# A change to a kernel

A Trainium2 kernel in raw Bass for eight cores. Each change is traced through the code before it is run; then its result is given, and at the end why.

## The inputs

From the reference program:

~~~python
kernel_name = 'mk_recurrent_d1_jaxref_1024_19e06c'
def setup_inputs(seed: int = 0):
    np.random.seed(seed)
    _w = jnp.asarray
    def _L0_attn_setup():
        import jax, jax.numpy as jnp
        import numpy as np
        EMBED_DIM = 1024
        NUM_HEADS = 16
        CONTEXT = 250
        MAX_PERIOD = 10000.0
        HEAD_DIM = EMBED_DIM // NUM_HEADS
        def _apply_rope(q, k):
            B, H, T, D = q.shape
            ds = jnp.arange(D // 2, dtype=jnp.float32)
            freqs = jnp.exp(ds * (-np.log(MAX_PERIOD) * 2.0 / D))
            ts = jnp.arange(T, dtype=jnp.float32)
            ang = ts[:, None] * freqs[None, :]
            cos = jnp.cos(ang)
            sin = jnp.sin(ang)
            def rot(x):
                xr = x.reshape(B, H, T, D // 2, 2)
                xa, xb = (xr[..., 0], xr[..., 1])
                ya = xa * cos - xb * sin
                yb = xa * sin + xb * cos
                return jnp.stack([ya, yb], axis=-1).reshape(B, H, T, D)
            return (rot(q), rot(k))
        key = jax.random.key(seed)
        k1, k2, k3 = jax.random.split(key, 3)
        B, T = (2, 2048)
        query = jax.random.normal(k1, (B, T, EMBED_DIM), jnp.float32)
        in_proj_w = jax.random.normal(k2, (3 * EMBED_DIM, EMBED_DIM), jnp.float32) * EMBED_DIM ** (-0.5)
        out_proj_w = jax.random.normal(k3, (EMBED_DIM, EMBED_DIM), jnp.float32) * EMBED_DIM ** (-0.5)
        return {'query': query, 'in_proj_w': in_proj_w, 'out_proj_w': out_proj_w}
    _L0_attn_in = _L0_attn_setup()
    def _L0_ffn_setup():
        import jax, jax.numpy as jnp
        import numpy as np
        import math
        D_IN = 1024
        FEATURES = (4096, 4096, 1024)
        BATCH, SEQ = (8, 2048)
        def _conn_dense(kernel_bool, x):
            w = jnp.where(kernel_bool, jnp.float32(1.0), jnp.float32(-1.0))
            return x @ w
        key = jax.random.key(seed)
        kx, kk0, kk1, kk2 = jax.random.split(key, 4)
        x = jax.random.normal(kx, (BATCH, SEQ, D_IN), dtype=jnp.float32)
        k0 = jax.random.randint(kk0, (2 * D_IN, FEATURES[0]), 0, 2).astype(jnp.bool_)
        k1 = jax.random.randint(kk1, (FEATURES[0], FEATURES[1]), 0, 2).astype(jnp.bool_)
        k2 = jax.random.randint(kk2, (FEATURES[1], FEATURES[2]), 0, 2).astype(jnp.bool_)
        s0 = jnp.asarray(1.0 / math.sqrt(2 * D_IN), dtype=jnp.float32)
        s1 = jnp.asarray(1.0 / math.sqrt(FEATURES[0]), dtype=jnp.float32)
        s2 = jnp.asarray(1.0 / math.sqrt(FEATURES[1]), dtype=jnp.float32)
        return {'x': x, 'k0': k0, 'k1': k1, 'k2': k2, 's0': s0, 's1': s1, 's2': s2}
    _L0_ffn_in = _L0_ffn_setup()
    _d = {
        "L0_attn_query": _L0_attn_in["query"],
        "L0_attn_in_proj_w": _L0_attn_in["in_proj_w"],
        "L0_attn_out_proj_w": _L0_attn_in["out_proj_w"],
        "L0_ffn_k0": _L0_ffn_in["k0"],
        "L0_ffn_k1": _L0_ffn_in["k1"],
        "L0_ffn_k2": _L0_ffn_in["k2"],
        "L0_ffn_s0": _L0_ffn_in["s0"],
        "L0_ffn_s1": _L0_ffn_in["s1"],
        "L0_ffn_s2": _L0_ffn_in["s2"],
    }
    _x0 = _d["L0_attn_query"]
    _d["L0_attn_query"] = jax.random.normal(jax.random.fold_in(jax.random.key(seed), 1), (8, 2048, 1024), dtype=_x0.dtype)
    del _x0
    return _d
~~~

## The kernel

This version passes the check below. Parts that the changes do not touch are left out, as marked.

~~~python
import numpy as np
import ml_dtypes
import concourse.bass as bass
import concourse.mybir as mybir
from concourse.bass_utils import run_bass_kernel_spmd
F32 = mybir.dt.float32
F16 = mybir.dt.float16
BF16 = mybir.dt.bfloat16
F8 = mybir.dt.float8e4
U8 = mybir.dt.uint8
U16 = mybir.dt.uint16
U32 = mybir.dt.uint32
# ... lines 13 to 16 left out
NB = 4
NEG_BIG = -1.0e30
H2_SCALE = 2.0 ** -10
F1_ORDER = [1, 6, 2, 7, 5, 4, 3]
F2_ORDER = [1, 2, 5, 6, 7, 4, 3]
QUAD = dict(a11=0, a21=1, a12=2, a22=3, s2=4, s3=5, s4=6)
LEFT = {1: "a11", 2: "a12", 3: "s4", 4: "a22", 5: "a21", 6: "s2", 7: "s3"}
# ... lines 24 to 34 stand in the diff
def out_tile(b, n):
    if b == 0:
        return n % 4, n // 4
    return [(0, 0), (1, 0), (2, 1), (3, 1), (2, 0), (3, 0), (0, 1), (1, 1)][n]
def build_nc():
    nc = bass.Bass("TRN2", target_bir_lowering=False, dynamic_dma_scratch_size=4096)
# ... lines 41 to 52 left out
    dw0 = nc.dram_tensor("w0s", [8, 128, 4096], U8, kind="Internal")
# ... lines 54 to 58 left out
    def at(name, shape, dtype, base, off):
        return nc.alloc_sbuf_tensor_at(name, shape, dtype, offset=nc.lookup_mloc(base).addr + off)
# ... lines 61 to 67 left out
    vv = [sbuf(f"v{i}", [128, 1024], BF16) for i in range(6)]
# ... lines 69 to 96 left out
    ps = [nc.alloc_psum_tensor(f"ps{i}", [128, 512], F32) for i in range(8)]
# ... lines 98 to 107 left out
    s_stage = [sem(f"dma_stage{i}") for i in range(4)]
    s_pst = [sem(f"dma_P_store{i}") for i in range(4)]
    s_dst = [sem(f"dma_D_store{i}") for i in range(4)]
# ... lines 111 to 125 left out
    p_qk = sem("pe_qk")
    p_v = sem("pe_v")
# ... lines 128 to 130 left out
    p_op = sem("pe_outproj")
# ... lines 132 to 138 left out
    a_cast = sem("act_cast")
    a_v = sem("act_v")
# ... lines 141 to 158 left out
    v_xn = sem("dve_ln_norm")
    v_d0 = sem("dve_D")
    v_conv = sem("dve_conv")
    v_x3 = sem("dve_X3")
# ... lines 163 to 171 left out
    v_rope = sem("dve_rope")
# ... lines 173 to 185 left out
    def f1_done(b, g, m):
        return 7 * wg(b, g) + F1_ORDER.index(m) + 1
    def f2_done(b, c, m):
        return 7 * wg2(b, 0) + 2 * F2_ORDER.index(m) + c + 1
# ... lines 190 to 218 left out
    def ring_tile(key):
        return ringF[ring[key][0]]
# ... lines 221 to 230 left out
    def wp_tile(kind, j):
        return j % 2 if kind == "qk" else 2 + j % 2
    def wp_row(kind, j):
        return {"qk": j, "v": 8 + j, "wo": 12 + j}[kind]
    q_count, p_stores, p_seen = {}, [0] * 4, {}
    q_loads = [0] * 4
    for b in range(NB):
# ... lines 238 to 248 stand in the diff
            if b:
                q_loads[t] += 1
# ... lines 251 to 258 stand in the diff
        return first[1] if g == 0 else ringP[2]
    def y_tile(g):
        return first[2] if g == 0 else ringP[3]
    def quad(h, name):
        return h[:, QUAD[name] * 4096:(QUAD[name] + 1) * 4096]
    def first_col(b, i):
# ... lines 265 to 269 left out
    def pt_done(b, s):
        c, h = divmod(s, 2)
        return s_pt[c % 2][h], 16 * (4 * b + c // 2 + 1)
    def ring_key_free(key):
        kind = key[0]
        if kind == "a":
            g = key[1]
            return [(p_f0, 4 * g + 4), (s_dst[g % 4], 16 * (g // 4 + 1))]
        if kind == "b":
            return [(v_d0, key[1] + 1)]
# ... lines 280 to 296 left out
    with nc.Block() as block:
        @block.sync
        def _(e):
            held = {}
            def load(key, src):
                slot, _n = ring[key]
                for s, val in held.get(slot, []):
# ... lines 304 to 306 left out
            def load_seq(n):
                key = ring_seq[n]
                if key[0] == "d":
                    if key[1] == 1:
                        e.wait_ge(s_dst[key[2] % 4], 16 * 2)
                    load(key, dw0.ap()[key[2]])
                elif key[0] == "f1":
                    _k, b, g, m = key
                    if m in RAW:
                        load(key, dk1.ap()[g, RAW[m]])
                    else:
                        load(key, dw1.ap()[g, TSUM[m]])
                else:
                    _k, b, m, i = key
                    if m in RAW:
                        load(key, dk2.ap()[RAW[m], i])
                    else:
                        load(key, dw2.ap()[TSUM[m], i])
            def load_r(g, qi):
                load(("r", g, qi), dk1.ap()[g, qi])
            def prob_transpose(b, s):
                c, h = divmod(s, 2)
# ... lines 329 to 333 left out
            def xn_transpose(t):
                e.wait_ge(v_xn, t + 1)
# ... lines 336 to 338 left out
            def load_q(b, kind, j):
                t = WO_TILE[j] if kind == "wo" else wp_tile(kind, j)
                if kind == "qk":
                    if j >= 2:
                        e.wait_ge(p_qk, 16 * b + 2 * (j - 2) + 2)
                    else:
                        e.wait_ge(p_op, 8 * b - (0 if j else 4 if b == 1 else 2))
                elif kind == "v":
                    if j >= 2:
                        e.wait_ge(p_v, 8 * b + 4)
                    else:
                        e.wait_ge(p_op, 8 * b - (0 if j else 4 if b == 1 else 2))
                elif t == 0:
                    e.wait_ge(p_qk, 16 * b + 14)
                elif t == 1:
                    e.wait_ge(p_qk, 16 * b + 16)
                else:
                    e.wait_ge(p_v, 8 * b + 8)
                if b == 1 or b == 2 and kind != "wo":
                    e.wait_ge(s_pst[t], 16 * p_seen[(b, kind, j)])
                if b == 2:
                    e.wait_ge(s_pst[t], 16 * p_stores[t])
                e.dma_start(ringP[t][:].bitcast(BF16), dwb.ap()[wp_row(kind, j)]).then_inc(s_Q[t], 16)
# ... lines 362 to 378 left out
            for g in range(2):
                for qi in (3, 1, 0, 2):
                    load_r(g, qi)
            k2_seq = list(K2_SLOT)
            k2_at = {43: [0], 47: [1], 48: [2], 49: [3], 50: [4], 54: [5], 55: [6], 56: [7]}
# ... lines 384 to 396 stand in the diff
                    g, pos = divmod(t, 7)
                    if b:
                        if t:
                            load_seq(base + 15 + t)
                    elif g < 8:
# ... lines 402 to 414 left out
                    if b == 0:
                        for i in k2_at.get(t, []):
                            load(("k2",) + k2_seq[i], dk2.ap()[k2_seq[i][0], k2_seq[i][1]])
                if b + 1 < NB:
                    load_tables(b + 1)
# ... lines 420 to 431 stand in the diff
                        e.wait_ge(s_t3[i], 16 * 4)
                        e.wait_ge(s_t4[i], 16 * 4)
                    e.wait_ge(s_w2, 16 * 6)
                    e.wait_ge(s_w2a, 16 * 2)
                else:
                    for pos in range(7):
                        if b + 1 < NB and pos == 5:
                            load_q(b + 1, "qk", 0)
                            load_q(b + 1, "v", 0)
                        if b + 1 < NB and pos == 6:
                            load_q(b + 1, "v", 1)
                            load_q(b + 1, "qk", 1)
                        for n in (base + 72 + 2 * pos, base + 73 + 2 * pos):
                            if n < len(ring_seq):
                                load_seq(n)
            for n in range(8):
                tt, fh = out_tile(NB - 1, n)
                e.wait_ge(v_out, 8 * (NB - 1) + n + 1)
                rows = slice((NB - 1) * 512 + tt * 128, (NB - 1) * 512 + (tt + 1) * 128)
# ... lines 451 to 453 left out
                e.wait_ge(s_fin[i], 16 * 2)
        @block.gpsimd
        def _(e):
            for i in range(2):
                e.memset(Pb[i][:], 0.0).then_inc(g_set, 1)
# ... lines 459 to 473 stand in the diff
                t = wp_tile(kind, j)
                e.wait_ge(a_cast, cast_no(b, n))
                e.dma_start(dwb.ap()[wp_row(kind, j)], ringP[t][:].bitcast(BF16)).then_inc(s_pst[t], 16)
            def store_t(g, which):
                if which == 0:
                    e.wait_ge(v_t1, g + 1)
                    e.dma_start(dw1.ap()[g, 0], ring_tile(("r", g, 1))[:]).then_inc(s_t1[g % 2], 16)
# ... lines 481 to 486 left out
                else:
                    e.wait_ge(a_t4, 2 * g + 2)
                    e.dma_start(dw1.ap()[g, 3], ring_tile(("r", g, 2))[:]).then_inc(s_t4[g % 2], 16)
            def load_x(t):
                if t > 4:
                    e.wait_ge(v_xn, t)
                e.dma_start(xb[:], dx.ap()[t * 128:(t + 1) * 128, :]).then_inc(s_x, 16)
            def load_wo(j):
                t = WO_TILE[j]
# ... lines 496 to 506 left out
                e.dma_start(ringP[t][:].bitcast(BF16), dwp.ap()[wp_row("wo", j)]).then_inc(s_P[t], 16)
            def store_w2(w, i):
                if w == 0:
                    e.wait_ge(v_w2, i + 1)
                    e.dma_start(dw2.ap()[0, i], ring_tile(("k2", 1, i))[:]).then_inc(s_w2a, 16)
# ... lines 512 to 518 left out
            def load_ob(b, n):
                tt, fh = out_tile(b, n)
# ... lines 521 to 529 left out
                rows = slice(b * 512 + tt * 128, b * 512 + (tt + 1) * 128)
                e.dma_start(ob[n % 4][:], dx.ap()[rows, fh * 512:fh * 512 + 512]).then_inc(s_ob[n % 4], 16)
            def store_out(b, n):
                tt, fh = out_tile(b, n)
                e.wait_ge(v_out, 8 * b + n + 1)
                rows = slice(b * 512 + tt * 128, b * 512 + (tt + 1) * 128)
                e.dma_start(dout.ap()[rows, fh * 512:fh * 512 + 512], ob[n % 4][:]).then_inc(s_out[n % 4], 16)
            e.dma_start(sc, dsc.ap()).then_inc(s_const, 16)
# ... lines 538 to 553 stand in the diff
            for g in range(8):
                if g == 0:
                    store_t(0, 0)
                if g == 7:
                    load_wo(0)
                store_t(g, 3)
# ... lines 560 to 562 left out
                    store_t(g + 1, 1)
                if g in (0, 2, 4):
                    load_x(5 + g // 2)
            for n in range(4):
                load_ob(0, n)
            for j in (1, 2, 3):
# ... lines 569 to 576 stand in the diff
                    if n < 2:
                        store_w2(0, n)
                        store_w2(2, n)
                    if n % 2:
                        store_w2(1, n // 2)
                        store_w2(3, n // 2)
                    j = n
                    t = WO_TILE[j]
                    e.wait_ge(s_P[t], 16)
# ... lines 586 to 596 stand in the diff
                        load_x(4 * (b + 1) + j)
                for n in range(4):
                    load_ob(b, n)
                for n in range(8):
                    if b + 1 < NB:
                        store_out(b, n)
# ... lines 603 to 605 left out
        def _(e):
# ... lines 607 to 610 left out
            def warm(count):
                for _i in range(count):
                    e.matmul(ps[5][:], Pb[0][:, 0:128], Pb[0][:, 0:512], start=True, stop=True)
            def ln_transposes(t):
                bk = 7 - t % 2
                e.wait_ge(v_xn, t + 1)
# ... lines 617 to 619 left out
                for c in range(8):
                    ins = e.transpose(ps[bk][:].bitcast(F16)[:, c * 128:(c + 1) * 128],
# ... lines 622 to 624 left out
            def f0_unit(b, g, u):
                k = 4 * g + u
                bk = k % 3
                wait_bank(bk)
                if b == 0:
                    key = ("a", g)
                    e.wait_ge(v_d0, g + 1)
                else:
                    key = ("d", b, g)
                    ring_wait(e, key)
                w = ring_tile(key)[:].bitcast(F8)
                for kc in range(8):
                    col = (u * 8 + kc) * 128
                    ins = e.matmul(ps[bk][:], w[:, col:col + 128], xn[:, kc * 512:kc * 512 + 512],
                                   start=kc == 0, stop=kc == 7)
                ins.then_inc(p_f0, 1)
                bank_free[bk] = (a_f0, 32 * b + k + 1)
            def wait_p(b, kind, j):
# ... lines 643 to 649 stand in the diff
                    e.wait_ge(s_Q[t], 16 * q_count[(b, kind, j)])
            def qk_unit(b, g, isk):
                bk = 3 + isk
                wait_bank(bk)
                wait_p(b, "qk", g)
                w = ringP[wp_tile("qk", g)][:].bitcast(BF16)
                for kc in range(8):
                    col = (isk * 8 + kc) * 128
                    ins = e.matmul(ps[bk][:], w[:, col:col + 128], xn[:, kc * 512:kc * 512 + 512],
                                   start=kc == 0, stop=kc == 7)
                ins.then_inc(p_qk, 1)
                bank_free[bk] = (v_rope, 16 * b + 2 * g + isk + 1)
            def v_unit(b, g):
                half, tt = divmod(g, 4)
                bk = 5 + g % 2
                wait_bank(bk)
                wait_p(b, "v", 2 * half)
                wait_p(b, "v", 2 * half + 1)
                for kc in range(8):
                    w = ringP[wp_tile("v", 2 * half + kc // 4)][:].bitcast(BF16)
                    ins = e.matmul(ps[bk][:], xn[:, kc * 512 + tt * 128:kc * 512 + tt * 128 + 128],
                                   w[:, kc % 4 * 512:kc % 4 * 512 + 512], start=kc == 0, stop=kc == 7)
                ins.then_inc(p_v, 1)
# ... lines 673 to 678 stand in the diff
                    f = first_col(b, i)
                    for hh in range(2):
                        bk = 3 + 2 * j + hh
                        wait_bank(bk)
                        o = hh * 64
                        ins = e.matmul(ps[bk][:, f:384],
                                       qT[o:o + 64, c * 512 + i * 128:c * 512 + i * 128 + 128],
                                       kT[o:o + 64, c * 768 + i * 128 + f:c * 768 + i * 128 + 384],
                                       start=True, stop=True)
# ... lines 688 to 693 stand in the diff
                for i in range(4):
                    f = first_col(b, i)
                    for o in range(f, 384, 128):
                        kt = 4 * b + i - 2 + o // 128
                        for hh in range(2):
                            h = 2 * c + hh
                            blk = (i * 2 + hh) * 384 + o
                            ins = e.matmul(ps[7][hh * 64:hh * 64 + 64, i * 128:(i + 1) * 128],
                                           vv[kt % 6][:, h * 64:h * 64 + 64],
# ... lines 703 to 705 left out
            def product(b, g, m):
                w_no = wg(b, g)
                if b == 0:
# ... lines 709 to 712 left out
                    w = {1: first[3] if g == 0 else ring_tile(("r", g, 0)), 2: y_tile(g), 3: ring_tile(("r", g, 3)),
                         4: ring_tile(("r", g, 2)), 5: ring_tile(("r", g, 1)), 6: x2_tile(g), 7: x3_tile(g)}[m]
                else:
# ... lines 716 to 720 left out
                    w = ring_tile(key)
# ... lines 722 to 740 left out
                for fc in range(2):
                    for kc in range(16):
                        col = (fc * 16 + kc) * 128
                        ins = e.matmul(ps[bk][:, fc * 256:fc * 256 + 256], w[:, col:col + 128],
# ... lines 745 to 754 left out
            def product2(b, c, m):
# ... lines 756 to 778 left out
                for kc in range(16):
# ... lines 780 to 785 left out
                    w = ring_tile(key)[:].bitcast(F8)
                    ins = e.matmul(ps[bk][:], a[:, kc * 256 + c * 128:kc * 256 + c * 128 + 128],
# ... lines 788 to 796 left out
            def plain2(n):
                tt, fh = out_tile(0, n)
                th, c = divmod(tt, 2)
                bk = n % 4
                wait_bank(bk)
                for kh in range(2):
# ... lines 803 to 809 left out
                    for kc in range(16):
                        ins = e.matmul(ps[bk][:], a[:, kc * 256 + c * 128:kc * 256 + c * 128 + 128],
# ... lines 812 to 815 left out
            def outproj(b, n):
                tt, fh = out_tile(b, n)
# ... lines 818 to 820 left out
                for j in (2 * fh, 2 * fh + 1):
                    wait_p(b, "wo", j)
                wait_bank(bk)
                for c in range(8):
                    w = ringP[WO_TILE[2 * fh + c // 4]][:].bitcast(BF16)
                    ins = e.matmul(ps[bk][:], qT[:, c * 512 + tt * 128:c * 512 + tt * 128 + 128],
                                   w[:, c % 4 * 512:c % 4 * 512 + 512], start=c == 0, stop=c == 7)
                ins.then_inc(p_op, 1)
# ... lines 829 to 833 left out
                ln_transposes(t)
                if t < 3:
                    warm(6)
            for b in range(NB):
                if b == 0:
# ... lines 839 to 860 stand in the diff
                    product(b, g, F1_ORDER[pos])
                if b == 0:
                    for n in range(8):
                        for k in OP_BEFORE0.get(n, []):
                            outproj(0, k)
                        plain2(n)
                    outproj(0, 7)
                else:
                    for k in range(14):
                        for n in OP_BEFORE.get(k, []):
# ... lines 871 to 873 left out
        def _(e):
# ... lines 875 to 880 left out
            def ln_evict(t):
                e.wait_ge(p_xT, t + 1)
                dst = xn[:].rearrange("p (c n) -> p c n", c=8)[:, :, t * 128:(t + 1) * 128]
                src = ps[7 - t % 2][:].bitcast(F16).rearrange("p (c n) -> p c n", c=8)
                e.copy(dst, src).then_inc(a_xT, 1)
# ... lines 886 to 896 stand in the diff
            def f0_evict(b, g, u):
                k = 4 * g + u
                kh, fc = divmod(u, 2)
                e.wait_ge(p_f0, 32 * b + k + 1)
                if b == 1 and k == 0:
                    e.wait_ge(s_w2, 16 * 6)
                dst = h1[:, 0:16384].rearrange("p (kh th kc n) -> p kh th kc n", kh=2, th=2, kc=16)[:, kh, :, 2 * g + fc]
                e.activation(dst, ps[k % 3][:].rearrange("p (th n) -> p th n", th=2), AF.Relu,
                             scale=sg[:, 0:1]).then_inc(a_f0, 1)
# ... lines 906 to 918 left out
            def av_evict(b, c):
                e.wait_ge(p_av, 8 * b + c + 1)
                e.copy(qT[:, c * 512:(c + 1) * 512], ps[7][:]).then_inc(a_av, 1)
            def h2_part(name, g):
                return quad(h2, name)[:, g * 512:(g + 1) * 512]
            def f1_evict(b, g, m):
                w_no = wg(b, g)
                par = w_no % 2
                if m == 1:
# ... lines 928 to 930 left out
                    e.copy(s1[par][:], ps[0][:]).then_inc(a_s1, 1)
                elif m == 2:
                    e.wait_ge(p_w, f1_done(b, g, 2))
                    e.activation(h2_part("a11", g), ps[0][:], AF.Relu, scale=sg[:, 1:2]).then_inc(a_c11, 1)
# ... lines 935 to 943 left out
            def t_cast(g, which, half):
                cols = slice(half * 2048, half * 2048 + 2048)
                if which == 2:
                    t, s, bias, scale = x2_tile(g), a_t2, 3.0, -2.0
                else:
                    t, s, bias, scale = ring_tile(("r", g, 2)), a_t4, -4.0, 2.0
                e.wait_ge(v_x4, g + 1)
                e.activation(t[:, cols].bitcast(F8), t[:, cols], AF.Copy, bias=bias, scale=scale,
                             saturate=False).then_inc(s, 1)
# ... lines 953 to 957 left out
                e.activation(gb[n % 2][:], src, AF.Silu, scale=fin[:]).then_inc(s, 1)
            e.wait_ge(g_set, 3)
            for t in range(4):
                ln_inv(t)
                if t:
# ... lines 963 to 988 stand in the diff
                    g, pos = divmod(t, 7)
                    s, r = divmod(t, 3)
                    if s < 16 and r < 2:
                        exps(b, s, r)
                    if t % 6 == 3 and t >= 9:
# ... lines 994 to 997 left out
                    if b == 0 and g < 8:
                        if pos < 2:
                            t_cast(g, 4, pos)
                        elif g + 1 < 8:
                            if pos in (4, 5):
                                t_cast(g + 1, 2, pos - 4)
                if b == 0:
                    for n in range(8):
                        e.wait_ge(p_pl, n + 1)
                        silu(0, n, ps[n % 4][:])
                        if n < 4:
                            i, w = divmod(n, 2)
# ... lines 1010 to 1013 left out
                else:
                    for k in range(14):
                        m, c = F2_ORDER[k // 2], k % 2
                        w_no = wg2(b, c)
                        if m == 1:
                            e.wait_ge(p_w, f2_done(b, c, 1))
                            e.wait_ge(a_r21, w_no - 1)
                            e.copy(s1[c][:], ps[3 * c][:]).then_inc(a_s1, 1)
                        elif m == 2:
                            e.wait_ge(p_w, f2_done(b, c, 2))
                            silu(b, c, ps[3 * c][:])
# ... lines 1025 to 1034 left out
        def _(e):
# ... lines 1036 to 1051 left out
            def ln_norm(t, buf):
# ... lines 1053 to 1064 left out
                e.tensor_scalar(dst[:], buf[:], lnst[:, o + 12:o + 13], lnst[:, o + 15:o + 16],
                                op0=ALU.subtract, op1=ALU.mult).then_inc(v_xn, 1)
            def diff(dst, plus2, minus, done):
                mark(e.tensor_tensor(dst.bitcast(U16), plus2.bitcast(U16), minus.bitcast(U16), op=ALU.subtract))
                settle()
                e.tensor_scalar(dst.bitcast(U32), dst.bitcast(U32), 6, None,
                                op0=ALU.logical_shift_left).then_inc(done, 1)
# ... lines 1072 to 1074 left out
            def conv0(g):
                ring_wait(e, ("a", g))
                ring_wait(e, ("b", g))
                a = ring_tile(("a", g))[:]
                b2 = ring_tile(("b", g))[:]
                or2(b2)
                diff(a, b2, a, v_d0)
            def signs(dst, src, done):
                e.tensor_scalar(dst, src, 7, 0xB8B8B8B8, op0=ALU.logical_shift_left,
                                op1=ALU.bitwise_xor).then_inc(done, 1)
            def conv(key):
# ... lines 1086 to 1088 left out
                w = ring_tile(key)[:].bitcast(U32)
                signs(w, w, v_conv)
            def wsum(g, q):
                r = [ring_tile(("r", g, qi))[:] for qi in range(4)]
                x3, x2, y = x3_tile(g)[:], x2_tile(g)[:], y_tile(g)[:]
                if q == 1:
                    ring_wait(e, ("r", g, 3))
                    ring_wait(e, ("r", g, 1))
                    if g == 0:
# ... lines 1098 to 1104 stand in the diff
                    or2(r[1])
                    e.tensor_tensor(x3.bitcast(U16), r[1].bitcast(U16), r[3].bitcast(U16),
                                    op=ALU.subtract).then_inc(v_x3, 1)
                elif q == 2:
                    ring_wait(e, ("r", g, 0))
                    if g == 0:
# ... lines 1111 to 1117 stand in the diff
                    e.wait_ge(v_x3, g + 1)
                    e.tensor_tensor(x2.bitcast(U16), x3.bitcast(U16), r[0].bitcast(U16),
                                    op=ALU.subtract).then_inc(v_x2, 1)
                    e.wait_ge(v_x2, g + 1)
                    e.tensor_scalar(x3.bitcast(U32), x3.bitcast(U32), 6, None,
                                    op0=ALU.logical_shift_left).then_inc(v_t3, 1)
                elif q == 3:
                    ring_wait(e, ("r", g, 2))
# ... lines 1126 to 1132 stand in the diff
                    e.wait_ge(v_y, g + 1)
                    e.tensor_tensor(r[2].bitcast(U16), r[2].bitcast(U16), x2.bitcast(U16),
                                    op=ALU.add).then_inc(v_x4, 1)
                elif q == 4:
                    diff(r[1], r[1], r[0], v_t1)
                elif q == 5:
                    if g == 0:
                        e.wait_ge(a_cast, 12)
# ... lines 1141 to 1146 left out
            def rope(b, g, isk):
                n = 16 * b + 2 * g + isk
                dst = kT[:, g * 768 + 256:g * 768 + 768] if isk else qT[:, g * 512:(g + 1) * 512]
                bank = ps[3 + isk]
                sw, tr = swp[n % 2], rtr[n % 2]
                e.wait_ge(p_qk, n + 1)
                if n >= 2:
                    e.wait_ge(v_rope, n - 1)
                mark(e.stream_shuffle(sw[:], bank[:], swmask))
                mark(e.tensor_mul(tr[:], bank[:], cosb[:]))
                e.wait_ge(v_own, own - 1)
                mark(e.tensor_mul(sw[:], sw[:], sinb[:]))
                settle()
                e.tensor_add(dst, tr[:], sw[:]).then_inc(v_rope, 1)
            def h1_sums(b, g):
                cols = slice(g * 512, (g + 1) * 512)
                a11, a21, a12, a22, t2, t3, t4 = [quad(h1, n)[:, cols]
                                                  for n in ("a11", "a21", "a12", "a22", "s2", "s3", "s4")]
                e.wait_ge(a_f0, 32 * b + 4 * g + 4)
                if b == 1 and g == 0:
                    e.wait_ge(s_w2, 16 * 6)
                mark(e.tensor_sub(t3, a11, a21))
                settle()
                mark(e.tensor_add(a21, a21, a22))
                settle()
                mark(e.tensor_sub(t2, a21, a11))
                settle()
                e.tensor_sub(t4, t2, a12).then_inc(v_h1, 1)
# ... lines 1175 to 1200 left out
            def combine(b, w_no, m, bk, done):
                par = w_no % 2
                e.wait_ge(p_w, done)
                if m == 6:
# ... lines 1205 to 1207 left out
                    e.tensor_add(s2[par][:], s1[par][:], ps[bk + 1][:]).then_inc(d_s2, 1)
                elif m == 7:
                    if w_no >= 2:
                        e.wait_ge(a_r22, w_no - 1)
                    e.tensor_add(s3[par][:], s1[par][:], ps[bk + 1][:]).then_inc(d_s3, 1)
                elif m == 5:
                    e.wait_ge(d_s3, w_no + 1)
                    e.tensor_sub(s3[par][:], s3[par][:], ps[bk + 2][:]).then_inc(d_c22, 1)
                elif m == 4:
                    e.tensor_add(s1[par][:], s1[par][:], ps[bk + 1][:]).then_inc(d_c21, 1)
                elif m == 3:
                    e.tensor_sub(s2[par][:], s2[par][:], ps[bk + 2][:]).then_inc(d_c12, 1)
            def rowmax(b, s, j):
# ... lines 1221 to 1225 left out
                for hh in range(2):
                    e.wait_ge(p_sc, 2 * n + hh + 1)
                    col = 2 * (n % 4) + hh
                    e.tensor_tensor_reduce(Tb[n % 2][:, hh * 384 + f:hh * 384 + 384], ps[3 + 2 * j + hh][:, f:384],
# ... lines 1230 to 1244 left out
            def finish(b, n):
# ... lines 1246 to 1248 left out
                e.wait_ge(p_op, gn + 1)
                e.tensor_mul(gb[n % 2][:], gb[n % 2][:], ps[6 + n % 2][:]).then_inc(v_mul, 1)
# ... lines 1251 to 1253 left out
            def w2_conv(j):
                qi, area, m = [(0, "a11", 1), (2, "a12", 2), (1, "s2", 6), (3, "s3", 7)][j]
                e.wait_ge(p_w, f1_done(0, 7, m))
                for i in range(2):
                    ring_wait(e, ("k2", qi, i))
                    ins = e.tensor_scalar(quad(h1, area)[:, i * 2048:(i + 1) * 2048].bitcast(U32),
                                          ring_tile(("k2", qi, i))[:].bitcast(U32), 7, 0xB8B8B8B8,
                                          op0=ALU.logical_shift_left, op1=ALU.bitwise_xor)
                ins.then_inc(v_w2c, 1)
            def w2_sums(i):
                r = [ring_tile(("k2", qi, i))[:] for qi in range(4)]
# ... lines 1265 to 1286 left out
            settle()
            mark(e.tensor_scalar(fin[:], sc[:, 2:3], sab[:, 1:2], sab[:, 0:1], op0=ALU.mult, op1=ALU.mult))
            settle()
            mark(e.tensor_scalar_mul(fin[:], fin[:], 4.0 / H2_SCALE))
            settle()
            e.tensor_scalar_mul(sg[:, 1:2], sg[:, 1:2], H2_SCALE).then_inc(v_scal, 1)
# ... lines 1293 to 1313 stand in the diff
                    for i in range(4):
                        e.wait_ge(s_out[i], 16 * 2 * b)
                for t in range(56):
                    g, pos = divmod(t, 7)
                    if t:
                        pg, pm = (t - 1) // 7, F1_ORDER[(t - 1) % 7]
                        if pm in (6, 7, 5, 4, 3):
                            combine(b, wg(b, pg), pm, 0, f1_done(b, pg, pm))
                    s, r = divmod(t, 3)
# ... lines 1323 to 1327 left out
                    if b == 0:
                        if t < 2:
                            wsum(0, 4 + 2 * t)
                        if g + 1 < 8 and pos:
                            wsum(g + 1, pos)
# ... lines 1333 to 1385 left out
def _prep(L0_attn_query, L0_attn_in_proj_w, L0_attn_out_proj_w,
# ... lines 1387 to 1392 left out
    wo = wout.reshape(2, 512, 2, 4, 128).transpose(0, 2, 4, 3, 1).reshape(4, 128, 2048)
    wp = np.ascontiguousarray(np.concatenate([wqk, wv, wo]))
# ... lines 1395 to 1429 left out
~~~

## The check

Each version is built for the chip and then run in the instruction-level simulator with its race detector on. The run must end, and the outputs must be finite and agree with the reference within bounds. A version can fail by a data race, a semaphore race, a deadlock, NaN or inf, wrong values, a read of memory that it has not written, or a refusal by the build. The simulator fills memory that was never written with NaN and refuses most reads of bytes that still belong to an earlier tile. The race detector takes semaphore waits and drains, with what follows from them, as order. Queue order serves between TensorE's matmuls and transposes, except in the row-tile case below; on another engine it does not order a compute instruction's write after an earlier compute instruction's read, whatever the distance. It also counts as data races, when nothing orders them, two engines on one PSUM bank and 32-partition quadrant, reads included; two matmuls from different row tiles of one tiling mode into one bank and quadrant; and two Pool instructions in which different Q7 cores both read or both write the same 16 partitions, the cores being counted from each operand's start partition. A wait on an engine's compute instruction covers its earlier compute instructions. Most reads of SBUF or PSUM bytes last written under another tensor's name are refused, padding included.

## Change 1, to the kernel above

~~~diff
--- before.py
+++ after.py
@@ -24,11 +24,13 @@
 BANK = {1: 0, 2: 0, 6: 1, 7: 1, 4: 1, 5: 2, 3: 2}
 RAW = {1: 0, 2: 2, 3: 3}
 TSUM = {5: 0, 6: 1, 7: 2, 4: 3}
-GROUP_ORDER = ["f f q f k f v".split()] * 7 + ["q k f f v f f".split()]
+FIRST_F = 8
+ROUND = "f q f k f v".split()
 LN_SLOT = [4, 17, 30, 43]
 WP_ORDER = [("qk", 0), ("v", 0), ("v", 1), ("qk", 1), ("qk", 2), ("qk", 3), ("qk", 4), ("v", 2), ("v", 3),
             ("qk", 5), ("qk", 6), ("qk", 7)]
-WP_CASTS = {0: 4, 1: 5, 2: 6, 3: 7, 4: 10, 5: 11, 6: 12, 7: 12}
+WP_CASTS = {-1: 3, 0: 4, 1: 5, 2: 6, 3: 7, 4: 10, 5: 11, 6: 12, 7: 12}
+KEPT0 = 8
 WO_TILE = [0, 2, 3, 1]
 OP_BEFORE = {2: [0], 3: [1], 7: [2], 8: [3], 10: [4], 11: [5], 12: [6], 13: [7]}
 OP_BEFORE0 = {2: [0, 1], 3: [2], 4: [3], 5: [4], 6: [5], 7: [6]}
@@ -238,11 +240,11 @@
         for n, (kind, j) in enumerate(WP_ORDER):
             t = wp_tile(kind, j)
             p_seen[(b, kind, j)] = p_stores[t]
-            if b >= 2 or b == 1 and n < 4:
+            if b >= 2 or b == 1 and n >= KEPT0:
                 q_loads[t] += 1
                 q_count[(b, kind, j)] = q_loads[t]
             else:
-                p_stores[t] += b == 1 or n < 4
+                p_stores[t] += b == 1 or n >= KEPT0
         for j in range(4):
             t = WO_TILE[j]
             p_seen[(b, "wo", j)] = p_stores[t]
@@ -251,8 +253,15 @@
                 q_count[(b, "wo", j)] = q_loads[t]
             else:
                 p_stores[t] += 1
+    seen0 = [p_seen[(0, "wo", WO_TILE.index(t))] for t in range(4)]
     def cast_no(b, n):
-        return n + 1 if b == 0 else 12 + n - 3
+        return 12 * b + n + 1
+    def phase_a():
+        f = 0
+        for r in range(-1, 8):
+            for kind in ROUND if r >= 0 else ["f"] * FIRST_F:
+                yield kind, r, f if kind == "f" else r
+                f += kind == "f"
     def x3_tile(g):
         return first[0] if g == 0 else ringP[g % 2]
     def x2_tile(g):
@@ -384,13 +393,17 @@
             for b in range(NB):
                 base = 78 * (b - 1)
                 if b:
-                    for g in range(8):
-                        load_seq(base + 8 + g)
-                        if b >= 2 and g < 6:
-                            load_q(b, "qk", g + 2)
-                            if g == 3:
+                    load_seq(base + 8)
+                    load_seq(base + 9)
+                    for r in range(8):
+                        if r in (1, 2, 3, 5, 6, 7):
+                            load_seq(base + 8 + [0, 2, 3, 4, 0, 5, 6, 7][r])
+                        if r == 3:
+                            if b >= 2:
                                 load_q(b, "v", 2)
-                                load_q(b, "v", 3)
+                            load_q(b, "v", 3)
+                        if b >= 2 and r < 6 or 3 <= r < 6:
+                            load_q(b, "qk", r + 2)
                     for j in range(4):
                         load_q(b, "wo", j)
                 for t in range(57):
@@ -420,12 +433,8 @@
                 if b == 0:
                     for n in range(4):
                         load_seq(n)
-                    load_q(1, "qk", 0)
-                    load_q(1, "v", 0)
                     for n in range(4, 8):
                         load_seq(n)
-                    load_q(1, "v", 1)
-                    load_q(1, "qk", 1)
                     e.wait_ge(s_t2, 16 * 8)
                     for i in range(2):
                         e.wait_ge(s_t1[i], 16 * 4)
@@ -459,15 +468,12 @@
             e.memset(eps[:], 1e-5).then_inc(g_set, 1)
             def load_stage(b, n):
                 kind, j = WP_ORDER[n]
-                if b == 0:
-                    if n >= 4:
-                        e.wait_ge(a_cast, n - 3)
-                    elif n >= 2:
-                        e.wait_ge(v_xn, 2 * (n - 1))
-                elif n >= 8:
-                    e.wait_ge(a_cast, cast_no(1, n - 4))
-                else:
+                if n >= 4:
+                    e.wait_ge(a_cast, cast_no(b, n - 4))
+                elif b:
                     e.wait_ge(p_pl, 8 if n % 2 else 6)
+                elif n >= 2:
+                    e.wait_ge(v_xn, 2 * (n - 1))
                 e.dma_start(stage[n % 4][:], dwp.ap()[wp_row(kind, j)]).then_inc(s_stage[n % 4], 16)
             def store_p(b, n):
                 kind, j = WP_ORDER[n]
@@ -538,16 +544,18 @@
             e.wait_ge(s_x0[3], 16)
             for n in range(4):
                 load_stage(0, n)
-            loaded, stored = 4, 0
-            for g in range(8):
-                e.wait_ge(v_d0, g + 1)
-                e.dma_start(dw0.ap()[g], ring_tile(("a", g))[:]).then_inc(s_dst[g % 4], 16)
-                while stored < min(4, WP_CASTS[g]):
+            loaded, stored, kept = 4, KEPT0, 0
+            for r in range(-1, 8):
+                while kept < min(8, [2, 3, 4, 5, 6, 7, 8, 8, 8][r + 1]):
+                    e.wait_ge(v_d0, kept + 1)
+                    e.dma_start(dw0.ap()[kept], ring_tile(("a", kept))[:]).then_inc(s_dst[kept % 4], 16)
+                    kept += 1
+                while loaded < min(12, WP_CASTS[r] + 4):
+                    load_stage(0, loaded)
+                    loaded += 1
+                while stored < WP_CASTS[r]:
                     store_p(0, stored)
                     stored += 1
-                while loaded < min(12, WP_CASTS[g] + 4):
-                    load_stage(0, loaded)
-                    loaded += 1
             load_x(4)
             store_t(0, 2)
             store_t(0, 1)
@@ -569,8 +577,8 @@
                 load_wo(j)
             for n in range(8):
                 if n == 6:
-                    load_stage(1, 4)
-                    load_stage(1, 6)
+                    load_stage(1, 0)
+                    load_stage(1, 2)
                 store_out(0, n)
                 if n < 4:
                     load_ob(0, n + 4)
@@ -586,11 +594,11 @@
                     e.dma_start(dwb.ap()[wp_row("wo", j)], ringP[t][:].bitcast(BF16)).then_inc(s_pst[t], 16)
             for b in range(1, NB):
                 if b == 1:
-                    load_stage(1, 5)
-                    load_stage(1, 7)
-                    for n in range(4, 12):
+                    load_stage(1, 1)
+                    load_stage(1, 3)
+                    for n in range(KEPT0):
                         store_p(1, n)
-                        if n < 8:
+                        if n + 4 < KEPT0:
                             load_stage(1, n + 4)
                 if b + 1 < NB:
                     for j in range(4):
@@ -643,7 +651,7 @@
                 n = WP_ORDER.index((kind, j)) if kind != "wo" else 0
                 if kind == "wo" and b == 0:
                     e.wait_ge(s_P[WO_TILE[j]], 16)
-                elif kind != "wo" and (b == 0 or b == 1 and n >= 4):
+                elif kind != "wo" and (b == 0 or b == 1 and n < KEPT0):
                     e.wait_ge(a_cast, cast_no(b, n))
                 else:
                     t = WO_TILE[j] if kind == "wo" else wp_tile(kind, j)
@@ -673,6 +681,7 @@
                 bank_free[bk] = (a_v, 8 * b + g + 1)
             def scores(b, s):
                 c = s // 2
+                e.wait_ge(v_rope, 16 * b + 2 * c + 2)
                 for j in range(2):
                     i = 2 * (s % 2) + j
                     n = 32 * b + 2 * s + j
@@ -688,6 +697,8 @@
                         ins.then_inc(p_sc, 1)
                         bank_free[bk] = (v_ttr, 2 * n + hh + 1)
             def attend(b, c):
+                if c == 0:
+                    e.wait_ge(a_v, 8 * b + 8)
                 for h in range(2):
                     e.wait_ge(*pt_done(b, 2 * c + h))
                 wait_bank(7)
@@ -839,22 +850,16 @@
                     e.wait_ge(a_xT, 4)
                 else:
                     e.wait_ge(s_xT, 16 * 4 * b)
-                for g in range(8):
-                    u = 0
-                    for kind in GROUP_ORDER[g]:
-                        if kind == "f":
-                            f0_unit(b, g, u)
-                            u += 1
-                        elif kind == "v":
-                            v_unit(b, g)
-                        else:
-                            qk_unit(b, g, int(kind == "k"))
+                for kind, _r, j in phase_a():
+                    if kind == "f":
+                        f0_unit(b, j // 4, j % 4)
+                    elif kind == "v":
+                        v_unit(b, j)
+                    else:
+                        qk_unit(b, j, int(kind == "k"))
                 for t in range(56):
                     g, pos = divmod(t, 7)
                     if t % 3 == 0 and t // 3 < 16:
-                        if t == 0:
-                            e.wait_ge(v_rope, 16 * b + 16)
-                            e.wait_ge(a_v, 8 * b + 8)
                         scores(b, t // 3)
                     if t % 6 == 3 and t >= 9:
                         attend(b, (t - 9) // 6)
@@ -886,11 +891,14 @@
             def cast(b, n):
                 kind, j = WP_ORDER[n]
                 t = wp_tile(kind, j)
-                e.wait_ge(s_stage[n % 4], 16 * (n // 4 + 1 + 2 * b))
-                if kind == "qk" and j >= 2:
-                    e.wait_ge(p_qk, 16 * b + 2 * (j - 2) + 2)
-                elif kind == "v" and j >= 2:
-                    e.wait_ge(p_v, 8 * b + 4)
+                e.wait_ge(s_stage[n % 4], 16 * (n // 4 + 1 + 3 * b))
+                if j >= 2:
+                    if kind == "qk":
+                        e.wait_ge(p_qk, 16 * b + 2 * (j - 2) + 2)
+                    else:
+                        e.wait_ge(p_v, 8 * b + 4)
+                elif b:
+                    e.wait_ge(p_op, 8 if j else 4)
                 if p_seen[(b, kind, j)]:
                     e.wait_ge(s_pst[t], 16 * p_seen[(b, kind, j)])
                 e.copy(ringP[t][:].bitcast(BF16), stage[n % 4][:]).then_inc(a_cast, 1)
@@ -963,26 +971,22 @@
                     ln_evict(t - 1)
             ln_evict(3)
             e.wait_ge(v_scal, 1)
-            cast(0, 0)
             for b in range(NB):
-                done = 1 if b == 0 else 4
-                for g in range(8):
-                    u = 0
-                    for kind in GROUP_ORDER[g]:
-                        if kind == "f":
-                            f0_evict(b, g, u)
-                            u += 1
-                        if kind == "v":
-                            e.wait_ge(p_v, 8 * b + g + 1)
-                            half, tt = divmod(g, 4)
-                            e.copy(vv[(4 * b + tt) % 6][:, half * 512:half * 512 + 512],
-                                   ps[5 + g % 2][:]).then_inc(a_v, 1)
-                        if b < 2 and done < WP_CASTS[g] and (u == 2 or kind == "k"):
-                            cast(b, done)
-                            done += 1
-                    if b == 0 and g == 7:
-                        t_cast(0, 2, 0)
-                        t_cast(0, 2, 1)
+                done = 0
+                for kind, r, j in phase_a():
+                    if kind == "f":
+                        f0_evict(b, j // 4, j % 4)
+                    if kind == "v":
+                        e.wait_ge(p_v, 8 * b + j + 1)
+                        half, tt = divmod(j, 4)
+                        e.copy(vv[(4 * b + tt) % 6][:, half * 512:half * 512 + 512],
+                               ps[5 + j % 2][:]).then_inc(a_v, 1)
+                    if done < min(WP_CASTS[r], 12 if b == 0 else KEPT0 if b == 1 else 0) and (r >= 0 or j >= 4):
+                        cast(b, done)
+                        done += 1
+                if b == 0:
+                    t_cast(0, 2, 0)
+                    t_cast(0, 2, 1)
                 for t in range(57):
                     if t:
                         f1_evict(b, (t - 1) // 7, F1_ORDER[(t - 1) % 7])
@@ -1098,7 +1102,7 @@
                         e.wait_ge(a_cast, 9)
                     elif g <= 2:
                         e.wait_ge(p_qk, 16)
-                        e.wait_ge(s_pst[g % 2], 16)
+                        e.wait_ge(s_pst[g % 2], 16 * seen0[g % 2])
                     if g >= 3:
                         e.wait_ge(p_w, f1_done(0, g - 2, 7))
                         e.wait_ge(s_t3[g % 2], 16 * (g // 2))
@@ -1111,7 +1115,7 @@
                         e.wait_ge(a_cast, 10)
                     if g == 1:
                         e.wait_ge(p_v, 8)
-                        e.wait_ge(s_pst[2], 16)
+                        e.wait_ge(s_pst[2], 16 * seen0[2])
                     if g >= 2:
                         e.wait_ge(p_w, f1_done(0, g - 1, 6))
                         e.wait_ge(s_t2, 16 * g)
@@ -1126,7 +1130,7 @@
                     if g == 0:
                         e.wait_ge(a_cast, 11)
                     if g == 1:
-                        e.wait_ge(s_pst[3], 16)
+                        e.wait_ge(s_pst[3], 16 * seen0[3])
                     if g >= 2:
                         e.wait_ge(p_w, f1_done(0, g - 1, 2))
                     signs(y.bitcast(U32), r[2].bitcast(U32), v_y)
@@ -1293,21 +1297,22 @@
             conv0(0)
             for b in range(NB):
                 e.wait_ge(s_tab, 32 * (b + 1))
-                for g in range(8):
-                    if b == 0 and g + 1 < 8:
-                        conv0(g + 1)
-                    if g:
-                        h1_sums(b, g - 1)
-                    rope(b, g, 0)
-                    rope(b, g, 1)
-                    if b == 0 and g == 6:
-                        wsum(0, 1)
-                    if b == 0 and g == 7:
-                        for q in (2, 5, 3):
+                if b == 0:
+                    conv0(1)
+                    conv0(2)
+                for r in range(8):
+                    if b == 0 and r in (0, 1, 2, 4, 5):
+                        conv0({0: 3, 1: 4, 2: 5, 4: 6, 5: 7}[r])
+                    for g in {0: (0, 1), 2: (2,), 3: (3,), 4: (4,), 6: (5,), 7: (6,)}.get(r, ()):
+                        h1_sums(b, g)
+                    rope(b, r, 0)
+                    rope(b, r, 1)
+                    if b == 0 and r >= 5:
+                        for q in {5: (1,), 6: (2, 5), 7: (3,)}[r]:
                             wsum(0, q)
-                h1_sums(b, 7)
                 if b:
                     conv(("f1", b, 0, 1))
+                h1_sums(b, 7)
                 if b == 0:
                     e.wait_ge(s_mask, 16)
                 else:
~~~

### Trace

1. The diff in order.
- Constants: `FIRST_F`, `ROUND`, `WP_CASTS[-1]`, `KEPT0`.
- Bookkeeping: casts with n >= 8 are stored in b=0, n < 8 in b=1. New `seen0`, `cast_no`, `phase_a`.
- Sync: loads of f1, q, v inside b >= 1 are rescheduled; four `load_q(1, ...)` are removed.
- Pool: stage loads, dw0 stores and `store_p` are reordered (s_stage, s_dst, s_pst, a_cast).
- PE: `wait_p` condition, the phase A order, v_rope and a_v waits moved into `scores` and `attend`.
- ACT: cast counts and waits, the phase A order.
- DVE: s_pst thresholds in `wsum`; conv0, h1_sums, wsum and conv order.

2. `phase_a`. Round -1 yields f0..f7; each of rounds 0..7 yields three f, one q, k, v: 8+24 = 32 f. Round 0 has f8-10, round 3 f17-19, round 7 f29-31. PE and ACT use the same generator, so p_f0, a_f0 and bank k%3 keep one order. The q, k and v counts stay 16 and 8.

3. Casts, b=0. Round -1 casts at j=4,5,6 (n=0,1,2); rounds 0..3 cast n=3,4,5,6; round 4 casts 7,8,9; round 5 casts 10; round 6 casts 11. Does PE need a later one? q0 needs n=0, v0 needs n=1,2, q1 needs n=3, q4 needs n=6, v4 needs n=7,8 and those casts precede ACT's v4 eviction. q5 needs n=9, q6 n=10, q7 n=11. Reverse waits: cast 4 waits p_qk 2 (round 0), cast 7 waits p_v 4 (round 3), cast 11 waits p_qk 12 (round 5). Each is met by earlier PE work, so no cycle.

4. Pool, b=0. Round -1 stores d0, d1 and loads stages 4,5,6 on a_cast 1,2,3. Round 4 loads n=11 on a_cast 8, then stores n=8, 9 on a_cast 9, 10; rounds 5 and 6 store 10 and 11. Cast 11 writes tile 1, whose `p_seen` is 1, and waits s_pst[1] >= 16 from store n=9, issued earlier. `load_x(4)` now follows a superset of its old waits. Dw0 stores go 2,3,4,5,6,7,8 by round 5, each on its v_d0; no Pool wait needs a later Pool action.

5. DVE, b=0. conv0 0,1,2 precede the loop; 3,4,5 come in rounds 0,1,2 and 6,7 in 4,5. PE needs g=3 at f12 (round 1), g=6 at f24 (round 5), g=7 at f28 (round 6): all earlier on DVE or independent. Can conv0(3) wait on a slot held by blocked work? Key a's release needs p_f0 4g+4 and s_dst; f0..f10 need only conv0 0..2, and Pool stores d0, d1 first. The slot table is left out, but even four slots close: conv0(4) would need p_f0 12, that is f11, which needs no later DVE work.
h1_sums: (0,1) at round 0 needs a_f0 8; (2) at round 2 needs 12 (f11, round 1); (5) at round 6 needs 24 (f23, round 5); (6) at round 7 needs 28 (f27, round 6). All are reachable.

6. wsum moves. q=1 in round 5 needs a_cast 9 (cast n=8, round 4). q=2 and q=5 in round 6 need 10 and 12; cast 11 is in ACT's round 6, needing f26 and store n=9, not DVE's later ropes. q=3 in round 7 needs 11. Some of the r loads behind them need a-slots: after rope(6) PE can run to f31, after rope(5) to f29. No stall appears.

7. `seen0`. Stores by tile in b=0: n=8 is v3, tile 3; n=9 tile 1; n=10 tile 0; n=11 tile 1. `p_seen` of wo gives [1,2,0,1]. x3 for g=1 overwrites ringP[1]: waits p_qk 16 and s_pst[1] 32. g=2 on ringP[0] waits 16. ringP[2] was not stored in b=0, so a threshold of 0 suffices, with p_v 8 for its readers. ringP[3] waits 16. The wait for 0 passes at once.

8. b=1 casts. s_stage: 16*(n//4+1+3) is right after three uses per stage in b=0. Stage loads 0 and 2 wait p_pl 6, 1 and 3 wait p_pl 8: the same stages and gates as the old 4..7. Is ringP still read by outproj? `e.wait_ge(p_op, 8 if j else 4)`: qk0 and v0 take tiles 0 and 2, wo 0 and 1, read by outproj 0..3; qk1 and v1 take tiles 1 and 3, read through 8. The wo stores are covered by `p_seen`: tile 0 count 2, tile 1 count 3, tile 2 count 1, tile 3 count 2. Cast 4 then waits for count 3 on tile 0, from store_p(1,0), which Pool issues before load_stage(1,4). Cast 7 on tile 2 waits count 2. The cast limit is 8.

9. b=1 reloads. Sync loads v3 in round 3: p_v 12, s_pst[3] 48 (v3, wo, v1). That count covers both the row's store and the tile's last store. qk5 in round 3: p_qk 24, s_pst[1] 80 (qk5, qk7, wo, qk1, qk3). qk6 in round 4: p_qk 26, s_pst[0] 80; qk7 in round 5: p_qk 28. `wait_p` uses s_Q for n >= 8 with q_count v3=1, qk5=1, qk6=1, qk7=2: matching issue order per tile. The wo loads follow with 2, 3 and 1 for tile 2. Each reuse waits for its reader, so one semaphore has no two loads in flight.

10. Ring loads, b >= 1. Indices: base+8, 9, then 10, 11, 12, 13, 14, 15 in rounds 1,2,3,5,6,7: each once, in order. Could they block a needed load_q? All eight d tiles were requested earlier. If base+12 needs d4 free, p_f0 20 is f19 in round 3, before v2/v3 are needed in round 4. base+13 needs f23 at the start of round 5; qk7 is needed in round 7. base+8 precedes DVE's moved conv. No cycle.

11. Moved PE waits. `scores` waits v_rope 16b+2c+2. Are banks still protected at t=0? bank_free[3] is v_rope 16b+15, bank 4 16b+16, banks 5 and 6 a_v 8b+7 and 8b+8, so the `wait_bank` calls retain nearly all of the removed waits. vv is first read in `attend`, c=0, after a_v 8b+8. qT and kT of chunk c are covered by the new wait; kT's history columns come from lines left out, yet the first matmul still follows rope (7,0) through bank 3.

12. Store semaphores. Could two stores on one s_pst be in flight across a wait? Tile 1's second store follows cast 11's wait for 16; wo on tile 1 follows wsum's 32; b=1 stores follow casts that waited `p_seen`. Each intermediate threshold is met uniquely.

13. No fault follows from the printed lines. The riskiest new access is the b=1 cast into ringP over the wo weights, closed by the p_op wait of 4 or 8 and the `p_seen` wait. Residual doubt lies in the ring slot table and the omitted kT lines. The forecast is a pass.

Verdict before the run: it passes the check (chance of passing: 77 in 100).

### Result

The version passed the check. It also gave the right result on a Trainium2 chip.

## Why change 1 passed

A near version failed with a data race:

~~~text
RaceCondition: Single-core race (core 0)
WRITE(ringP1) without proper synchronization with prior op READ(ringP1) that updates dma_P_store1 to 32, but this WRITE only waited on dma_P_store1 >= 16. The prior op is SDMA packets on SWDGE queue 0 (qPoolDynamic) engines 0,1,2,3,4,5,6,7,8,9,10,11,12,13,14,15 (#24 on engine 0).
Prior Instruction I-1112 :  PL DMACopy out=[dt.bfloat16@wps_set+1835008:[[2048, 128], [1, 2048]]] in=[dt.bfloat16@ringP1_set:[[2048, 128], [1, 2048]]] queue=qPoolDynamic mode=Copy oob_is_err=True cce_op=AluOpType.bypass single_packet=False ant_dge_precooked=False  update:S[dma_P_store1]+=16
[cut]
~~~

From that version to this one:

~~~diff
--- before.py
+++ after.py
@@ -254,4 +254,5 @@
             else:
                 p_stores[t] += 1
+    seen0 = [p_seen[(0, "wo", WO_TILE.index(t))] for t in range(4)]
     def cast_no(b, n):
         return 12 * b + n + 1
@@ -1102,5 +1103,5 @@
                     elif g <= 2:
                         e.wait_ge(p_qk, 16)
-                        e.wait_ge(s_pst[g % 2], 16)
+                        e.wait_ge(s_pst[g % 2], 16 * seen0[g % 2])
                     if g >= 3:
                         e.wait_ge(p_w, f1_done(0, g - 2, 7))
@@ -1115,5 +1116,5 @@
                     if g == 1:
                         e.wait_ge(p_v, 8)
-                        e.wait_ge(s_pst[2], 16)
+                        e.wait_ge(s_pst[2], 16 * seen0[2])
                     if g >= 2:
                         e.wait_ge(p_w, f1_done(0, g - 1, 6))
@@ -1130,5 +1131,5 @@
                         e.wait_ge(a_cast, 11)
                     if g == 1:
-                        e.wait_ge(s_pst[3], 16)
+                        e.wait_ge(s_pst[3], 16 * seen0[3])
                     if g >= 2:
                         e.wait_ge(p_w, f1_done(0, g - 1, 2))
~~~

The scratch tile that `wsum` makes for g=1 is the place where the near version broke. `x3_tile(1)` is `ringP[1]`, which earlier held weights. With `n >= KEPT0` as the new test, b=0 stores n=8 to 11 instead of n=0 to 3. Tile 1 then takes two stores (qk5 at n=9, qk7 at n=11) where it took one.

`seen0` comes to [1, 2, 0, 1] by tile. So `e.wait_ge(s_pst[g % 2], 16 * seen0[g % 2])` waits for 32 on tile 1 before DVE writes it, and both store DMAs have finished reading.

The near version kept `e.wait_ge(s_pst[g % 2], 16)`. Its message names a write of ringP1 that waited only for dma_P_store1 >= 16, against a DMA read that brings it to 32. That read fits `store_p(0, 11)`. The writer is cut from the message. Of the changed waits only this one rises, from 16 to 32 for g=1, while tiles 0 and 3 keep 16 and tile 2 falls to 0; the first write to ringP1 behind it is the `v_x3` subtraction for g=1.

The deciding rule is in the code and the message: each store adds 16 to the tile's semaphore, so a later compute write must be ordered after the last store's total, by semaphore waits or drains or what follows from them. The Trainium skill's DMA page says that only the full count shows a transfer done. `p_qk` at 16 covers the matmuls that read the tile, but not the DMA read.

The trace in hindsight. The forecast was right. Step 7 decided it: it counted two stores on tile 1 and the wait of 32, the place where the near version raced. Step 13 instead called the b=1 cast the riskiest access; its gates, recounted, hold.

Step 7 is false in "ringP[2] was not stored in b=0": the wo store for b=0 also reads it, once, as step 8's "tile 2 count 1" says. No store precedes the g=1 write, so the threshold 0 stands.

Steps 5 and 10 guessed ring slots, step 11 left kT's lines open and step 12 relied on the unprinted body of `load_wo`. The simulator pass settles these for its checks; the chip run gave the right result.

To carry over. When a change alters which tiles are stored to DRAM and how often, recount the store semaphore per tile and compare every constant wait that guards a later overwrite, in other engines' code too, with the new total.
